# A change to a kernel

A Trainium2 kernel in raw Bass. Each change is traced through the code before it is run; then its result is given, and at the end why.

## The inputs

From the reference program:

~~~python
kernel_name = 'mk_gnn_resnorm_d2_gnn_r8_e57a64'
~~~

The reference program's inputs, by name, type and shape:

~~~text
x: float32 [12500, 64]
src: int32 [400000]
dst: int32 [400000]
L0_gnn_W1: float32 [128, 64]
L0_gnn_b1: float32 [64]
L0_gnn_W2: float32 [64, 64]
L0_gnn_b2: float32 [64]
L1_gnn_W: float32 [64, 256]
L1_gnn_att_src: float32 [1, 4, 64]
L1_gnn_att_dst: float32 [1, 4, 64]
L1_gnn_bias: float32 [64]
~~~

## The kernel

This version passes the check below. Parts that the changes do not touch are left out, as marked.

~~~python
import concourse.bass as bass
from concourse import mybir
from contextlib import ExitStack
N, E, D, H = 12500, 400000, 64, 4
P = 128
NB = -(-N // P)
LAST = N - (NB - 1) * P
TG = 8
GE = TG * P
GS = 8
TS = TG * GS
NT = E // P
NG = -(-E // GE)
NS = -(-NG // GS)
G = NS * GS
T = G * TG
EP = T * P
XW = D + 1 + H
UW = H * (D + 1)
YW = UW + H + 1
BIG = 2.0 ** 100
STEPS = G + NB - 1
AHEAD = 2 * GS - 1
PAST = AHEAD + 1
BF = 3 * D
PADNODE = 1000000
NC = -(-NT // P)
RL = NT - (NC - 1) * P
NU = -(-NC // 4)
NCH = 7
BC = NB // NCH
PAIRS = NB // 2
FOURS = -(-NB // 4)
XCUT = [0, 32, 64, NB]
QCUT = [0, 32, 64, 80, NB]
EPS = 1e-5
def build(nc, x, src, dst, W1, b1, W2, b2, W, att_src, att_dst, bias, out, q_dram, x_dram, srcT_dram,
          dstT_dram, dst_dram):
    f32, i32, bf16 = mybir.dt.float32, mybir.dt.int32, mybir.dt.bfloat16
    ALU, ACT, AX = mybir.AluOpType, mybir.ActivationFunctionType, mybir.AxisListType
    ds = bass.ds
    ctx = ExitStack()
    with ctx:
        def sb(name, shape, dt=f32):
            return ctx.enter_context(nc.sbuf_tensor(name, shape, dt))
        def sem(name):
            return ctx.enter_context(nc.semaphore(name))
        state = sb("state", [P, NB * UW])
        big = sb("big", [P, 2 * TS * XW + NB * XW])
        x1 = big[:, 2 * TS * XW:].rearrange("p (b d) -> p b d", d=XW)
        Mx = x1[:, :, D + 1:XW]
        S = sb("S", [P, 5 * TG, P], bf16)
        ST = sb("ST", [P, TG, P], bf16)
        Y = sb("Y", [P, TG, YW])
        rowD = sb("rowD", [32, GE], i32)
        rowX = sb("rowX", [P, GE + 1])
        rowR = rowX[0:32, :]
        rowA = sb("rowA", [P, GE])
        rowF = rowA[0:32, :]
        idx = sb("idx", [P, 2, TS], i32)
        dstc = sb("dstc", [P, 2, TS])
        edgeM = sb("edgeM", [P, 2 * TS, H])
        edgeE = sb("edgeE", [P, 2 * TS, H + 1])
# ... lines 64 to 93 left out
        wf = max_flat[:, 0:2 * D].rearrange("p (a d) -> p a d", a=2)
# ... lines 95 to 100 left out
        pu = ctx.enter_context(nc.psum_tensor("pu", [P, 2 * 512], f32))
        ps = [ctx.enter_context(nc.psum_tensor(f"ps{i}", [P, 512], f32)) for i in range(6)]
# ... lines 103 to 109 left out
        g0r = big[:, 0:TS * BF].bitcast(bf16).rearrange("p (t d) -> p t d", d=BF)
        g1 = big[:, 0:2 * TS * XW].rearrange("p (t d) -> p t d", d=XW)
        h1 = Yf[:, 0:TG * D].rearrange("p (t d) -> p t d", d=D)
        az1 = Yf[:, TG * D:2 * TG * D].rearrange("p (t d) -> p t d", d=D)
        az2 = Yf[:, 2 * TG * D:3 * TG * D]
        h2 = ps[1][:, :]
        h2p = rowX[:, 0:3 * TG * D // 2].bitcast(bf16).rearrange("p (k c) -> p k c", k=3)
        h1T = rowA[:, 0:4 * P].rearrange("p (t e) -> p t e", e=P)
        Sf = S[:, 3 * TG:5 * TG, :].rearrange("p t n -> p (t n)").bitcast(f32).rearrange("p (t n) -> p t n", n=P)
        rows_i = big[:, 0:NC * P].bitcast(i32)
        rows_f = big[:, NC * P:2 * NC * P]
        srcT = big[:, 2 * NC * P:2 * NC * P + T].bitcast(i32)
        dstT = big[:, 2 * NC * P + T:2 * NC * P + 2 * T]
        ln_t = [big[:, c * BC * D:(c + 1) * BC * D].rearrange("p (b d) -> p b d", d=D) for c in range(2)]
        spare = 2 * NC * P + 2 * T
        stT = [big[0:D + 1, spare + 4 * P * k:spare + 4 * P * (k + 1)] for k in range(2)]
        res = [big[:, spare + 4 * P * k:spare + 4 * P * (k + 1)] for k in range(2, 4)]
        xT = [rowA[:, 0:BC // 2 * P], rowX[:, 0:BC // 2 * P]]
        o2 = [Yf[:, k * 512:(k + 1) * 512] for k in range(4)]
        names = "idb b2 b2in load clr wf pad cst idn b_ld bt rows_in rf rt rc q_out t_out d_out".split()
        s = {n: sem("s_" + n) for n in names}
        idx_in = [sem("idx_in0"), sem("idx_in1")]
        dst_in = [sem("dst_in0"), sem("dst_in1")]
        gath = [sem(f"gath{p}") for p in range(2)]
        slot = [[sem(f"slot{p}{r}") for r in range(GS)] for p in range(2)]
        ready = sem("ready")
        row_in = sem("row_in")
        fredge_flatd = sem("fredge_flatd")
        gdone = sem("gdone")
        LAGS = [{"rel": 0, "S": 0, "stp": 0, "sts": 0, "z0": 0, "z1": 0, "az0": 0,
# ... lines 140 to 144 left out
        L = [{n: sem(f"l{l}_{n}") for n in LAGS[l]} for l in range(2)]
        class Turn:
            def __init__(self, eng, l, sn, r=0, b=0, tail=-1):
                self.eng, self.l, self.sn, self.r, self.b, self.tail = eng, l, sn, r, b, tail
                self.values = {}
            def has(self, lag):
                return lag > self.tail
            def after(self, stage, back):
                if back not in self.values:
                    value = self.sn + (PAST + 1 - back)
                    self.values[back] = value if isinstance(value, int) else self.eng.snap(value)
                self.eng.wait_ge(L[self.l][stage], self.values[back])
        class Past:
            def __init__(self, eng, name, n, top):
                self.eng, self.top = eng, top
                self.regs = [eng.alloc_register(f"{name}{j}") for j in range(n)]
                for x in self.regs:
                    eng.reg_mov(x, 0)
            def back(self, n):
                return self.eng.snap(self.regs[n - 1], min_val=0, max_val=self.top)
            def push(self, value):
                for a, b in zip(self.regs[::-1], self.regs[-2::-1]):
                    self.eng.reg_mov(a, b)
                self.eng.reg_mov(self.regs[0], value)
        def tails(eng, l, turn):
            for k in range(max(LAGS[l].values())):
                turn(Turn(eng, l, STEPS + k, tail=k))
        def prime(eng, l, names):
            for n in names.split():
                eng.sem_inc(L[l][n], PAST - LAGS[l][n])
        spl = sem("split")
        clean = sem("clean")
        dvs = sem("sg_chain")
        sgp, sgv = sem("sg_pe"), sem("sg_dve")
# ... lines 179 to 182 left out
        vch = sem("dve_chain")
# ... lines 184 to 190 left out
        def supers(eng, body):
            with eng.Fori(0, NS // 2) as q:
                body(q * 2, q, 0)
                body(q * 2 + 1, q, 1)
            if NS % 2:
                body(NS - 1, NS // 2, 0)
        def apart(eng):
            eng.sem_inc(idle, 1)
        class Walk:
            def __init__(self, eng, name):
                self.eng = eng
                self.first, self.last, self.ahead = [eng.alloc_register(f"{name}_{x}") for x in ("first", "last", "ahead")]
                eng.reg_mov(self.first, 0)
                eng.reg_mov(self.last, self.block(AHEAD + 1))
                eng.reg_mov(self.ahead, 0)
            def block(self, at):
                return self.eng.value_load(Bt[0:1, ds(at, 1)], min_val=0, max_val=NB - 1)
            def steps(self, l, i, turn, arrive=None):
                eng = self.eng
                apart(eng)
# ... lines 211 to 224 left out
        def _(sp):
# ... lines 226 to 229 left out
            for k in range(3):
                top = min(XCUT[k + 1], NB - 1)
                sp.dma_start(x0[:, XCUT[k]:top, :], xr[:, XCUT[k]:top, :]).then_inc(x_in[k], 16)
            sp.wait_ge(s["clr"], 1)
            sp.dma_start(x0[0:LAST, NB - 1, :], x[(NB - 1) * P:N, :]).then_inc(x_in[2], 16)
            for h in range(2):
                sp.dma_start(w2d[h * D:(h + 1) * D, h * D:(h + 1) * D], W2[:, :]).then_inc(s["load"], 16)
            sp.dma_start(b2r[:, 0, 0:D], b2.rearrange("(a d) -> a d", a=1)).then_inc(s["load"], 16)
            for h in range(2):
                sp.dma_start(wsb[h * D:(h + 1) * D, :], W[:, :]).then_inc(s["load"], 16)
            sp.dma_start(biasb[:, :], bias.rearrange("(a d) -> a d", a=1).to_broadcast([P, D])).then_inc(s["load"], 16)
            sp.dma_start(attb[:, 0, :], att_src.rearrange("a h d -> a (h d)").to_broadcast([P, H * D])
                         ).then_inc(s["load"], 16)
            sp.dma_start(attb[:, 1, :], att_dst.rearrange("a h d -> a (h d)").to_broadcast([P, H * D])
                         ).then_inc(s["load"], 16)
            sp.dma_start(dst_dram[0:E].rearrange("(a c) -> a c", a=16),
                         dst.rearrange("(a c) -> a c", a=16)).then_inc(s["d_out"], 16)
            sp.wait_ge(s["pad"], 1)
            sp.dma_start(dst_dram[E:EP].rearrange("(a c) -> a c", a=2),
                         rowD[0:2, 0:(EP - E) // 2]).then_inc(s["d_out"], 16)
            def q_chunk(k):
                sp.wait_ge(tab0["v"], -(-QCUT[k + 1] // 4))
                sp.dma_start(q_dram.rearrange("(b p) d -> p b d", p=P)[:, QCUT[k]:QCUT[k + 1], :],
                             pq[:, 1, QCUT[k]:QCUT[k + 1], :, :].rearrange("p b k d -> p b (k d)")
                             ).then_inc(s["q_out"], 16)
            q_chunk(0)
            q_chunk(1)
            sp.wait_ge(s["rc"], NU)
            sp.dma_start(srcT_dram[:, :], srcT).then_inc(s["t_out"], 16)
            q_chunk(2)
            sp.wait_ge(s["b2"], 1)
            sp.dma_start(b2q[:, :], b2p[0:1, :, :]).then_inc(s["b2in"], 16)
            sp.wait_ge(s["rc"], 2 * NU)
            sp.dma_start(dstT_dram[:, :], dstT).then_inc(s["t_out"], 16)
            q_chunk(3)
            sp.wait_ge(s["t_out"], 32)
            def chunk(l, i, half):
                sp.wait_ge(gdone, i + (l * NS + 1))
                sp.dma_start(idx[:, half, :], srcT_dram[:, ds(i * TS, TS)]).then_inc(idx_in[half], 16)
                sp.wait_ge(fredge_flatd, i + (l * NS + 1))
                sp.dma_start(dstc[:, half, :], dstT_dram[:, ds(i * TS, TS)]).then_inc(dst_in[half], 16)
            def landed(q, half):
                apart(sp)
                for r in range(GS):
                    sp.wait_ge(slot[half][r], q * (16 * TG) + 16 * TG)
                    sp.sem_inc(ready, 1)
                sp.sem_inc(gdone, 1)
            for i in range(2):
                chunk(0, i, i)
            with sp.Fori(0, (NS - 2) // 2) as q:
                for half in range(2):
                    landed(q, half)
                    chunk(0, q * 2 + (half + 2), half)
            for i in range((NS - 2) // 2 * 2, NS):
                landed(i // 2, i % 2)
                if i + 2 < NS:
                    chunk(0, i + 2, i % 2)
            for c in range(NCH):
                sp.wait_ge(x1_ok, c + 1)
                sp.wait_ge(tab1["v"], c + 1)
                sp.dma_start(x_dram.rearrange("(b p) d -> p b d", p=P)[:, c * BC:(c + 1) * BC, :],
                             x1[:, c * BC:(c + 1) * BC, :]).then_inc(x_out, 16)
            def chunk1(i, q, half):
                chunk(1, i, half)
                sp.wait_ge(sgv, i * 4 + 1)
                for h in range(H):
                    sp.dma_start(rowD[h * GS:(h + 1) * GS, :],
                                 dst_dram[ds(i * (GS * GE), GS * GE)].rearrange("(g e) -> g e", g=GS)
                                 ).then_inc(row_in, 16)
            sp.wait_ge(s["d_out"], 32)
            supers(sp, chunk1)
            sp.wait_ge(L[1]["y1"], STEPS + PAST)
            for h in range(H):
                sp.dma_start(wf[(h % 2) * D:(h % 2 + 1) * D, h // 2, :], W[:, h * D:(h + 1) * D]
                             ).then_inc(s["wf"], 16)
            for c in range(NCH):
                sp.wait_ge(normed, NCH + c + 1)
                top = min((c + 1) * BC, NB - 1)
                sp.dma_start(out[c * BC * P:top * P, :].rearrange("(b p) d -> p b d", p=P),
# ... lines 309 to 312 left out
        def _(pool):
            nc.gpsimd.iota(iotaf[:, :], [[1, P]], base=0, channel_multiplier=0,
                           allow_small_or_imprecise_dtypes=True).then_inc(s["cst"], 1)
            nc.gpsimd.iota(blk[:, :], [[P, NB]], base=0, channel_multiplier=0,
                           allow_small_or_imprecise_dtypes=True).then_inc(s["cst"], 1)
            nc.gpsimd.memset(ident[:, :], 0.0).then_inc(s["idn"], 1)
            pool.wait_ge(s["idn"], 1)
            nc.gpsimd.affine_select(out=ident[:, :], in_=ident[:, :], compare_op=ALU.not_equal, fill=1.0,
                                    base=0, pattern=[[-1, P]], channel_multiplier=1).then_inc(s["idn"], 1)
            for l in range(2):
                if l == 0:
                    pool.wait_ge(s["q_out"], 16 * (len(QCUT) - 1))
                    pool.wait_ge(s["bt"], 2)
                    pool.wait_ge(s["t_out"], 32)
                else:
                    pool.wait_ge(x_out, 16 * NCH)
                def gathers(i, q, half):
                    n = q + 1 + (0 if l == 0 else (NS - NS // 2 if half == 0 else NS // 2))
                    pool.wait_ge(idx_in[half], n * 16)
                    def steps_before(r):
                        gone = pool.value_load(Bt[0:1, ds(i * GS + r, 1)], min_val=0, max_val=NB - 1)
                        return pool.snap(i * GS + gone + (r + PAST - AHEAD))
                    free = steps_before(0)
                    for r in range(GS):
                        pool.wait_ge(L[l]["y1" if l else "z1"], free)
                        apart(pool)
                        for t in range(r * TG, r * TG + TG):
                            o = (g1 if l else g0r)[:, half * TS + t, :]
                            nc.gpsimd.indirect_dma_start(
                                o, None, x_dram if l else q_dram,
                                bass.IndirectOffsetOnAxis(ap=idx[:, half, t:t + 1], axis=0)
                            ).then_inc(gath[half] if l else slot[half][r], 16)
                            if t % TG == TG - 1 and r < GS - 1:
                                free = steps_before(r + 1)
                supers(pool, gathers)
        @block.vector
        def _(dve):
            v = nc.vector
            count = [0]
            def link(ins):
                count[0] += 1
                ins.then_inc(vch, 1)
                dve.wait_ge(vch, count[0])
            link(v.memset(x0[:, NB - 1, :], 0.0))
            link(v.memset(onesb[:, :], 1.0))
            link(v.memset(w2d[:, :], 0.0))
            v.memset(w1[D:D + 1, D:2 * D], 0.0).then_inc(s["clr"], 1)
            v.memset(rowD[:, :], PADNODE).then_inc(s["pad"], 1)
            for k in range(2):
                link(v.memset(stT[k][D:D + 1, :], 1.0))
            link(v.memset(va2[:, :], 0.0))
            link(v.memset(S[:, :, :], 0.0))
            dve.sem_inc(sgv, 1)
            link(v.memset(srcT[:, NT:T], 0))
            link(v.memset(dstT[:, NT:T], float(PADNODE)))
            dve.wait_ge(s["b_ld"], 16)
            v.memset(Bt[0:1, 0:AHEAD], 0).then_inc(s["bt"], 1)
            link(v.tensor_scalar(Bt[0:1, AHEAD:AHEAD + NG], Bt[0:1, AHEAD:AHEAD + NG], 7, None, ALU.arith_shift_right))
            v.memset(Bt[0:1, AHEAD + NG:AHEAD + G + 2], NB - 1).then_inc(s["bt"], 1)
            dve.wait_ge(s["cst"], 2)
            dve.wait_ge(s["idn"], 2)
            link(v.tensor_copy(iotas[0][:, :], iotaf[:, :]))
            v.tensor_copy(identb[:, :], ident[:, :]).then_inc(s["idb"], 1)
            dve.wait_ge(w1_in, 48)
            v.tensor_tensor(w1[0:D, 0:D], w1[0:D, 0:D], w1[0:D, D:2 * D], ALU.subtract).then_inc(w1_ok, 1)
            def rows(k):
                dve.wait_ge(s["rows_in"], 32 * (k + 1))
                if k:
                    dve.wait_ge(s["rt"], NU)
                link(v.tensor_copy(rows_f[:, 0:(NC - 1) * P], rows_i[:, 0:(NC - 1) * P]))
                v.tensor_copy(rows_f[0:RL, (NC - 1) * P:NC * P],
                              rows_i[0:RL, (NC - 1) * P:NC * P]).then_inc(s["rf"], 1)
            def weights():
                dve.wait_ge(s["load"], 8 * 16)
                for k in range(2):
                    link(v.tensor_tensor(attb[:, k, :], attb[:, k, :], wsb[:, :], ALU.mult))
# ... lines 389 to 396 left out
                link(v.tensor_copy(b2p[:, 1, :], b2r[:, 1, :]))
                v.tensor_tensor(b2p[:, 2, :], b2r[:, 1, :], b2p[:, 1, :], ALU.subtract).then_inc(s["b2"], 1)
            def four(ap, n):
                return ap[:, 0:n * P].rearrange("p (b x d) -> p x b d", x=2, d=D)
# ... lines 401 to 419 left out
            def hv(ap, h):
                return ap[:, h * 4:(h + 1) * 4, :]
            def places(k, half):
                k.after("S", 1)
                v.tensor_scalar(rel[:, :], dstc[:, half, ds(k.r * TG, TG)], blk[:, ds(k.b, 1)], None,
                                ALU.subtract).then_inc(L[k.l]["rel"], 1)
            def onehot(k, buf):
                k.after("rel", 0)
                v.tensor_tensor(S[:, ds(buf, TG), :], iotas[k.l][:, :].unsqueeze(1).to_broadcast([P, TG, P]),
                                rel[:, :].unsqueeze(2).to_broadcast([P, TG, P]),
                                ALU.is_equal).then_inc(L[k.l]["S"], 1)
            blocks = Past(dve, "block", 4, NB - 1)
            def turn0(half):
                m = L[0]
                def turn(k):
                    if k.has(4):
                        k.after("U", 4)
                        k.after("acc", 5)
                        v.tensor_reduce(usum[:, :], ps[6][:, 0:BF].rearrange("p (k d) -> p d k", k=3),
                                        AX.X, ALU.add).then_inc(m["us"], 1)
                    if k.has(3):
                        k.after("mid", 3)
                        v.tensor_tensor(h2p[:, 2, :], h2, h2p[:, 1, :], ALU.subtract).then_inc(m["lo"], 1)
                    if k.has(0):
                        places(k, half)
                        onehot(k, (k.sn % 4) * TG)
                        k.peek()
                    elif k.has(3):
                        k.after("lo", 3)
                    if k.has(4):
                        b = blocks.back(4 - max(k.tail, 0))
                        k.after("us", 4)
                        v.tensor_tensor(x0[:, ds(b, 1), :], x0[:, ds(b, 1), :], usum[:, :].unsqueeze(1),
                                        ALU.add).then_inc(m["acc"], 1)
                    if k.has(1):
                        for h in range(2):
                            k.after(f"az{h}", 1)
                            v.tensor_tensor(hv(h1, h), ps[4 + h][:, 0:256].rearrange("p (t d) -> p t d", d=D),
                                            hv(az1, h), ALU.max).then_inc(m[f"h{h}"], 1)
                    if k.has(2):
                        k.after("az2", 2)
                        k.after("lo", 3)
                        v.tensor_tensor(h2, ps[7][:, :], az2, ALU.max).then_inc(m["h2"], 1)
                        k.after("hi", 2)
                        v.tensor_tensor(h2, h2, h2p[:, 0, :], ALU.subtract).then_inc(m["rest"], 1)
                    if k.has(0):
                        blocks.push(k.b)
                return turn
            walk0 = Walk(dve, "walk0")
            def steps0(i, q, half):
                dve.wait_ge(dst_in[half], (q + 1) * 16)
                walk0.steps(0, i, turn0(half))
                dve.sem_inc(fredge_flatd, 1)
            prime(dve, 0, "rel S h0 h1 h2 rest lo us acc")
            dve.sem_inc(fredge_flatd, 2)
            dve.wait_ge(s["rc"], 2 * NU)
            for n in (1, 2, 4, 5, 6, 7):
                link(v.memset(ps[n][:, :], 0.0))
            link(v.memset(rowX[:, :], 0.0))
            dve.wait_ge(s["b2in"], 16)
            link(v.memset(Y[:, :, :], 0.0))
            dve.sem_inc(clean, 1)
            supers(dve, steps0)
            tails(dve, 0, turn0(0))
            dve.wait_ge(L[0]["acc"], STEPS + PAST)
            prime(dve, 1, "y1")
            link(v.memset(x1[:, :, D:D + 1], 1.0))
            def chunk_of(ap, c):
                return ap[:, c * BC:(c + 1) * BC]
            def centre(y, c, base):
                mm = mean[:, c * BC:(c + 1) * BC]
                link(v.tensor_reduce(mm, y, AX.X, ALU.add))
                link(v.tensor_scalar(mm, mm, 1.0 / D, None, ALU.mult))
                v.tensor_tensor(y, y, mm.unsqueeze(2).to_broadcast([P, BC, D]), ALU.subtract).then_inc(centred, 1)
            def spreads(c, base):
                vv = var[:, c * BC:(c + 1) * BC]
                dve.wait_ge(squared, base + c + 1)
                link(v.tensor_reduce(vv, ln_t[c % 2], AX.X, ALU.add))
                v.tensor_scalar(vv, vv, 1.0 / D, EPS, ALU.mult, ALU.add).then_inc(spread, 1)
            def scale(y, c, base):
                vv = var[:, c * BC:(c + 1) * BC]
                dve.wait_ge(rooted, base + c + 1)
                link(v.reciprocal(vv, vv))
                v.tensor_tensor(y, y, vv.unsqueeze(2).to_broadcast([P, BC, D]), ALU.mult).then_inc(normed, 1)
            def logits(c):
                dve.wait_ge(tab1["m"], c + 1)
                po = ps[6 + c % 2][:, 0:BC * 2 * H].rearrange("p (b e) -> p b e", e=2 * H)
                v.tensor_copy(adst[:, c * BC:(c + 1) * BC, :], po[:, :, H:2 * H])
                v.tensor_copy(x1[:, c * BC:(c + 1) * BC, D + 1:XW], po[:, :, 0:H]).then_inc(tab1["v"], 1)
# ... lines 509 to 535 left out
            link(v.memset(ps[2][:, :], 0.0))
            link(v.memset(ps[6][:, :], 0.0))
            link(v.memset(ps[7][:, :], 0.0))
            link(v.memset(Y[:, :, :], 0.0))
            link(v.memset(mnew[:, :], 0.0))
            link(v.memset(warm[:, :], 0.0))
            link(v.memset(wb[:, :, :], 0.0))
            link(v.memset(Tm[:, :, :], 0.0))
            link(v.memset(ee[:, :, :], 1.0))
            prime(dve, 1, "rel S adx zz lz dw y0 nz nl np mnew dd old acc")
            dve.sem_inc(clean, 1)
            def maxima(i, q, half):
                def lk(n, ins):
                    ins.then_inc(dvs, 1)
                    dve.wait_ge(dvs, i * 8 + n)
                dve.wait_ge(gath[half], q * (16 * TS) + 16 * TS)
                dve.sem_inc(gdone, 1)
                gt = g1[:, half * TS:(half + 1) * TS, D + 1:XW].rearrange("p (g j) h -> p j h g", j=TG)
                for h in range(H):
                    a = v.tensor_copy(edgeA[:, :, h * GS:(h + 1) * GS], gt[:, :, h, :])
                a.then_inc(sgv, 1)
                dve.wait_ge(row_in, i * (16 * H) + 16 * H)
                lk(1, v.tensor_tensor(rowR[:, 1:GE], rowD[:, 1:GE], rowD[:, 0:GE - 1], ALU.not_equal))
                lk(2, v.tensor_scalar(rowR[:, 1:GE], rowR[:, 1:GE], -BIG, None, ALU.mult))
                dve.wait_ge(sgp, i * 2 + 1)
                for h in range(2):
                    lk(3 + h, v.tensor_tensor_scan(rowF[:, h * 512:h * 512 + 512],
                                                   rowR[:, h * 512:h * 512 + 512], ps[3 + h][0:32, :],
                                                   -BIG if h == 0 else rowF[:, 511:512], ALU.add, ALU.max))
                rowM = rowD[:, :].bitcast(f32)
                v.tensor_tensor_scan(rowM[:, ::-1], rowR[:, 1:GE + 1][:, ::-1], rowF[:, ::-1],
                                     -BIG, ALU.add, ALU.max).then_inc(sgv, 1)
                dve.wait_ge(sgv, i * 4 + 3)
                v.tensor_scalar(rowF[0:GS, :], rowR[0:GS, 1:GE + 1], -1.0, None, ALU.is_lt).then_inc(sgv, 1)
                dve.wait_ge(sgp, i * 2 + 2)
                own = ds(half * TS, TS)
                pm = ps[3][:, 0:TG * 32].rearrange("p (j h g) -> p j h g", j=TG, h=H)
                for h in range(H):
                    a = v.tensor_copy(edgeM[:, own, h].rearrange("p (g j) -> p j g", j=TG), pm[:, :, h, :])
                lk(5, a)
                fl = ps[3][:, 256:256 + TG * GS].rearrange("p (j g) -> p j g", j=TG)
                lk(6, v.tensor_copy(edgeE[:, own, H].rearrange("p (g j) -> p j g", j=TG), fl))
                lk(7, v.tensor_tensor(edgeE[:, own, 0:H], edgeM[:, own, :],
                                      edgeE[:, own, H:H + 1].to_broadcast([P, TS, H]), ALU.mult))
                lk(8, v.tensor_scalar(edgeE[:, own, H].rearrange("p (g j) -> p j g", j=TG), fl, BIG, None,
                                      ALU.mult))
                dve.sem_inc(sgv, 1)
            tiles = Past(dve, "tile", 3, 2 * TS - TG)
            blocks1 = Past(dve, "blk", 5, NB - 1)
            def weigh(k, h, at):
                k.after(f"U{h}", 4)
                rows = slice(h * 4, h * 4 + 4)
                v.tensor_tensor(Y[:, rows, 0:UW].rearrange("p t (h d) -> p t h d", h=H),
                                g1[:, ds(at + h * 4, 4), 0:D + 1].unsqueeze(2).to_broadcast([P, 4, H, D + 1]),
                                wb[:, rows, :].unsqueeze(3).to_broadcast([P, 4, H, D + 1]),
                                ALU.mult).then_inc(L[1][f"y{h}"], 1)
            def turn1(half):
                m = L[1]
                def turn(k):
# ... lines 595 to 608 left out
                    if k.has(5):
                        k.after("old", 5)
                        k.after("tm", 5)
                        v.tensor_tensor(ab, ab, Tm[:, :, :], ALU.add).then_inc(m["acc"], 1)
                    if k.has(2):
                        here = tiles.back(2 - t)
                        zf = zz[:, :, :, :].rearrange("p a t h -> p (a t h)")
                        k.after("ad", 2)
                        v.tensor_reduce(adx[:, :, :],
                                        ps[2][:, 0:TG * 3 * H].rearrange("p (t k h) -> p t h k", k=3, h=H),
                                        AX.X, ALU.add).then_inc(m["adx"], 1)
                    if k.has(4):
                        b = blocks1.back(4 - t)
# ... lines 622 to 624 left out
                        v.tensor_tensor(nz[:, 0:1, :], ends[:, UW:UW + H].unsqueeze(1), adst[:, ds(b, 1), :],
                                        ALU.add).then_inc(m["nz"], 1)
                    if k.has(2):
                        k.after("adx", 2)
# ... lines 629 to 635 left out
                    if k.has(2):
                        k.after("zz", 2)
                        v.scalar_tensor_tensor(lz[:, :, :, :].rearrange("p a t h -> p (a t h)"), zf, 0.2, zf,
                                               ALU.mult, ALU.max).then_inc(m["lz"], 1)
                    if k.has(4):
                        k.after("nl", 4)
                        v.scalar_tensor_tensor(nz[:, 2, :], ends[:, UW + H:YW].to_broadcast([P, H]), -BIG,
                                               nz[:, 1, :], ALU.add, ALU.add).then_inc(m["np"], 1)
                    if k.has(2):
                        k.after("lz", 2)
# ... lines 646 to 663 left out
            def steps1(i, q, half):
                maxima(i, q, half)
                dve.wait_ge(dst_in[half], (q + 1 + (NS - NS // 2 if half == 0 else NS // 2)) * 16)
                walk1.steps(1, i, turn1(half))
                dve.sem_inc(fredge_flatd, 1)
# ... lines 669 to 674 left out
            def heads(j):
                if j >= 4:
                    dve.wait_ge(fin["tp"], j - 3)
                v.tensor_tensor(o2[j % 4].rearrange("p (b h d) -> p b h d", b=2, h=H), acc[:, j * 2:j * 2 + 2, :, 0:D],
                                Mx[:, j * 2:j * 2 + 2, :].unsqueeze(3).to_broadcast([P, 2, H, D]), ALU.mult
                                ).then_inc(fin["st"], 1)
            def residual(g):
                n = min(8, NB - g * 8)
                dve.wait_ge(fin["m"], g * 4 + n // 2)
                v.tensor_tensor(x1[:, g * 8:g * 8 + n, 0:D], x1[:, g * 8:g * 8 + n, 0:D],
                                ps[6 + g % 2][:, 0:n * D].rearrange("p (b d) -> p b d", d=D), ALU.add
                                ).then_inc(fin["v"], 1)
# ... lines 687 to 702 left out
        def _(pe):
            t_ = nc.tensor
            pe.wait_ge(s["idn"], 2)
            def index_rows(k, q):
                pe.wait_ge(s["rf"], k + 1)
                u = k * NU + q
                if u >= 2:
                    pe.wait_ge(s["rc"], u - 1)
                for c in range(q * 4, min(q * 4 + 4, NC)):
                    n = P if c < NC - 1 else RL
                    last = t_.transpose(ps[u % 2][:, c % 4 * P:c % 4 * P + n], rows_f[0:n, c * P:c * P + P],
                                        ident[0:n, 0:n])
                last.then_inc(s["rt"], 1)
            for k in range(FOURS + 1):
                if k < FOURS:
                    if k * 4 in XCUT:
                        pe.wait_ge(x_in[XCUT.index(k * 4)], 32 if XCUT.index(k * 4) == 2 else 16)
                    if k >= 2:
                        pe.wait_ge(tab0["tc"], k - 1)
# ... lines 722 to 740 left out
            def transposes(k, buf):
                k.after("S", 0)
                k.after("sts", 1)
                hot = S[:, ds(buf, TG), :]
                o = ps[0][:, :].bitcast(bf16)
                for t in range(TG):
                    last = t_.transpose(o[:, t * P:t * P + P], hot[:, t, :], identb[:, :])
                last.then_inc(L[k.l]["stp"], 1)
            def turn0(half):
                m = L[0]
                def turn(k):
                    if k.has(3):
                        buf = ((k.sn + 1) % 4) * TG
                        hot = S[:, ds(buf, TG), :]
                        k.after("lo", 3)
                        k.after("us", 4)
                        for t in range(TG):
                            last = t_.matmul(ps[6][:, 0:BF].rearrange("p (k d) -> p k d", k=3), hot[:, t, :],
                                             h2p[:, :, t * D:t * D + D], start=(t == 0), stop=(t == TG - 1))
                        last.then_inc(m["U"], 1)
                    if k.has(0):
                        transposes(k, (k.sn % 4) * TG)
                    if k.has(1):
                        k.after("hts", 2)
                        for h in range(2):
                            k.after(f"h{h}", 1)
                            for j in range(2):
                                last = t_.transpose(ps[2][:, (h * 2 + j) * P:(h * 2 + j) * P + P],
                                                    h1[:, h * 4 + 2 * j:h * 4 + 2 * j + 2, :]
                                                    .rearrange("p t d -> p (t d)"), ident[:, :])
                        last.then_inc(m["htp"], 1)
                    if k.has(0):
                        k.after("sts", 0)
                        for h in range(2):
                            for j in range(3):
                                t_.matmul(ps[4 + h][:, 0:256], identb[:, :],
                                          g0[:, ds(k.r * TG + (half * TS + 4 * h), 4), j, :], start=(j == 0),
                                          stop=False, skip_group_check=True)
                            for t in range(4):
                                for j in range(3):
                                    last = t_.matmul(ps[4 + h][:, t * D:t * D + D], ST[:, h * 4 + t, :],
                                                     pq[:, 0, ds(k.b, 1), j, :], start=False,
                                                     stop=(t == 3 and j == 2), skip_group_check=True)
                            last.then_inc(m[f"z{h}"], 1)
                        k.peek()
                    if k.has(1):
                        k.after("h2", 2)
                        t_.matmul(ps[7][:, :], onesb[:, :], b2q[:, :], start=True, stop=False,
                                  skip_group_check=True)
                        k.after("hts", 1)
                        for j in range(4):
                            last = t_.matmul(ps[7][:, j * P:j * P + P], h1T[:, j, :], w2d[:, :], start=False,
                                             stop=(j == 3), skip_group_check=True)
                        last.then_inc(m["z2"], 1)
                return turn
            walk0 = Walk(pe, "pe_walk0")
            def steps0(i, q, half):
                walk0.steps(0, i, turn0(half), lambda g: pe.wait_ge(ready, g + 1))
# ... lines 799 to 839 left out
            def sums(k, h):
                k.after(f"sf{h}", 3)
                k.after(f"y{h}", 3)
                bank = pu[:, ds(((k.sn + 1) % 2) * 512, YW)]
                for t in range(h * 4, h * 4 + 4):
                    last = t_.matmul(bank, Sf[:, t, :], Y[:, t, :], start=(t == 0), stop=(t == 7))
                last.then_inc(L[1][f"U{h}"], 1)
# ... lines 847 to 871 left out
            def steps1(i, q, half):
                turns(i)
                walk1.steps(1, i, turn)
# ... lines 875 to 898 left out
        def _(act):
# ... lines 900 to 903 left out
            def rows(k):
                a = (src, dst)[k]
                if k:
                    act.wait_ge(s["rf"], 1)
                act.dma_start(rows_i[:, 0:(NC - 1) * P].rearrange("p (c e) -> p c e", e=P),
                              a[0:(NC - 1) * P * P].rearrange("(c p e) -> p c e", p=P, e=P)
                              ).then_inc(s["rows_in"], 16)
                act.dma_start(rows_i[0:RL, (NC - 1) * P:NC * P],
                              a[(NC - 1) * P * P:E].rearrange("(p e) -> p e", e=P)).then_inc(s["rows_in"], 16)
            def index_rows(k, q):
                act.wait_ge(s["rt"], k * NU + q + 1)
                n = min(4 * P, NT - q * 4 * P)
                a_.copy((srcT, dstT)[k][:, q * 4 * P:q * 4 * P + n], ps[(k * NU + q) % 2][:, 0:n]
                        ).then_inc(s["rc"], 1)
            def four(ap, n):
                return ap[:, 0:n * P].rearrange("p (b x d) -> p x b d", x=2, d=D)
            for k in range(FOURS + 2):
# ... lines 921 to 942 left out
                if 18 <= k < 18 + NU:
                    index_rows(1, k - 18)
            act.wait_ge(s["bt"], 2)
            def to_sbuf(k):
                k.after("stp", 0)
                a_.copy(ST[:, :, :], ps[0][:, :].bitcast(bf16).rearrange("p (t n) -> p t n", t=TG)
                        ).then_inc(L[k.l]["sts"], 1)
            def turn0(k):
                m = L[0]
                if k.has(0):
                    to_sbuf(k)
                if k.has(2):
                    k.after("U", 3)
                    k.after("h2", 2)
                    a_.copy(h2p[:, 0, :], h2).then_inc(m["hi"], 1)
                if k.has(1):
                    k.after("htp", 1)
                    a_.copy(h1T[:, :, :], ps[2][:, :].rearrange("p (t n) -> p t n", t=4)).then_inc(m["hts"], 1)
                if k.has(2):
                    k.after("rest", 2)
                    a_.copy(h2p[:, 1, :], h2).then_inc(m["mid"], 1)
                if k.has(0):
                    for h in range(2):
                        k.after(f"z{h}", 0)
                        a_.mul(az1[:, h * 4:h * 4 + 4, :],
                               ps[4 + h][:, 0:256].rearrange("p (t d) -> p t d", d=D), 0.01
                               ).then_inc(m[f"az{h}"], 1)
                        k.peek()
                if k.has(1):
                    k.after("z2", 1)
                    a_.mul(az2, ps[7][:, :], 0.01).then_inc(m["az2"], 1)
            walk0 = Walk(act, "act_walk0")
            def steps0(i, q, half):
                walk0.steps(0, i, turn0)
# ... lines 977 to 980 left out
            def square(y, c, base):
                act.wait_ge(centred, base + c + 1)
                if c >= 2:
                    act.wait_ge(spread, base + c - 1)
                a_.activation(ln_t[c % 2], y, ACT.Square).then_inc(squared, 1)
            def root(c, base):
                vv = var[:, c * BC:(c + 1) * BC]
                act.wait_ge(spread, base + c + 1)
                a_.activation(vv, vv, ACT.Sqrt).then_inc(rooted, 1)
# ... lines 990 to 1004 left out
            def ends(k, h, back):
                k.after(f"U{h}", back + 1)
                at = act_tiles.back(back - max(k.tail, 0))
                a_.copy(Y[:, h * 4:h * 4 + 4, UW:YW], edgeE[:, ds(at + h * 4, 4), :])
                a_.copy(Sf[:, h * 4:h * 4 + 4, :], S[:, ds(((k.sn + (3 - back)) % 3) * TG + 4 * h, 4), :]
                        ).then_inc(L[1][f"sf{h}"], 1)
            def turn1(half):
                m = L[1]
                def turn(k):
# ... lines 1014 to 1025 left out
                    if k.has(4):
                        k.after("dd", 4)
                        a_.activation(ee[:, :, :], dd[:, :, :], ACT.Exp).then_inc(m["e"], 1)
                        b = act_blocks.back(4 - max(k.tail, 0))
                        a_.copy(Mx[:, ds(b, 1), :], mnew[:, :].unsqueeze(1)).then_inc(m["mb"], 1)
                        k.after("e", 4)
                        for h in range(H):
# ... lines 1033 to 1042 left out
            def steps1(i, q, half):
                a_.activation(warm[:, 1:2], warm[:, 0:1], ACT.Exp)
                walk1.steps(1, i, turn1(half))
            prime(act, 1, "sts w sf0 sf1 e mb tm")
            act.wait_ge(clean, 2)
            act.wait_ge(sgv, 5)
            supers(act, steps1)
            tails(act, 1, turn1(0))
# ... lines 1051 to 1063 left out
_IN = ["x", "src", "dst", "L0_gnn_W1", "L0_gnn_b1", "L0_gnn_W2", "L0_gnn_b2", "L1_gnn_W", "L1_gnn_att_src",
       "L1_gnn_att_dst", "L1_gnn_bias"]
def kernel(**inputs):
# ... lines 1067 to 1070 left out
    nc = _bacc.Bacc("TRN2", target_bir_lowering=False, num_devices=1)
    f32, i32 = _mybir.dt.float32, _mybir.dt.int32
    arrays, args = {}, []
    for name in _IN:
        a = _np.ascontiguousarray(inputs[name])
        arrays["in_" + name] = a
        args.append(nc.dram_tensor("in_" + name, a.shape, _mybir.dt.from_np(a.dtype), kind="ExternalInput").ap())
    args.append(nc.dram_tensor("out_0", (N, D), f32, kind="ExternalOutput").ap())
    for name, shape, dt in (("q_dram", (NB * P, BF), _mybir.dt.bfloat16), ("x_dram", (NB * P, XW), f32),
                            ("srcT_dram", (P, T), i32), ("dstT_dram", (P, T), f32), ("dst_dram", (EP,), i32)):
        args.append(nc.dram_tensor(name, shape, dt, kind="Internal").ap())
    build(nc, *args)
    r = _run(nc, [arrays], core_ids=[0])
    return r.results[0]["out_0"]
~~~

## The check

Each version is built for the chip and then run in the instruction-level simulator with its race detector on. The run must end, and the outputs must be finite and agree with the reference within bounds. A version can fail by a data race, a semaphore race, a deadlock, NaN or inf, wrong values, a read of memory that it has not written, or a refusal by the build. The simulator fills memory that was never written with NaN and refuses most reads of bytes that still belong to an earlier tile.

## Change 1, to the kernel above

~~~diff
--- before.py
+++ after.py
@@ -35,7 +35,7 @@
 QCUT = [0, 32, 64, 80, NB]
 EPS = 1e-5
 def build(nc, x, src, dst, W1, b1, W2, b2, W, att_src, att_dst, bias, out, q_dram, x_dram, srcT_dram,
-          dstT_dram, dst_dram):
+          dstT_dram, flag_dram):
     f32, i32, bf16 = mybir.dt.float32, mybir.dt.int32, mybir.dt.bfloat16
     ALU, ACT, AX = mybir.AluOpType, mybir.ActivationFunctionType, mybir.AxisListType
     ds = bass.ds
@@ -116,6 +116,8 @@
         h2p = rowX[:, 0:3 * TG * D // 2].bitcast(bf16).rearrange("p (k c) -> p k c", k=3)
         h1T = rowA[:, 0:4 * P].rearrange("p (t e) -> p t e", e=P)
         Sf = S[:, 3 * TG:5 * TG, :].rearrange("p t n -> p (t n)").bitcast(f32).rearrange("p (t n) -> p t n", n=P)
+        FLAGS = E // P
+        edges = big[:, 2 * TS * (BF // 2):2 * TS * (BF // 2) + FLAGS + 1]
         rows_i = big[:, 0:NC * P].bitcast(i32)
         rows_f = big[:, NC * P:2 * NC * P]
         srcT = big[:, 2 * NC * P:2 * NC * P + T].bitcast(i32)
@@ -126,7 +128,7 @@
         res = [big[:, spare + 4 * P * k:spare + 4 * P * (k + 1)] for k in range(2, 4)]
         xT = [rowA[:, 0:BC // 2 * P], rowX[:, 0:BC // 2 * P]]
         o2 = [Yf[:, k * 512:(k + 1) * 512] for k in range(4)]
-        names = "idb b2 b2in load clr wf pad cst idn b_ld bt rows_in rf rt rc q_out t_out d_out".split()
+        names = "idb b2 b2in load clr wf pad cst idn b_ld bt rows_in rf rt rc q_out t_out flag_in flag flag_out".split()
         s = {n: sem("s_" + n) for n in names}
         idx_in = [sem("idx_in0"), sem("idx_in1")]
         dst_in = [sem("dst_in0"), sem("dst_in1")]
@@ -242,11 +244,6 @@
                          ).then_inc(s["load"], 16)
             sp.dma_start(attb[:, 1, :], att_dst.rearrange("a h d -> a (h d)").to_broadcast([P, H * D])
                          ).then_inc(s["load"], 16)
-            sp.dma_start(dst_dram[0:E].rearrange("(a c) -> a c", a=16),
-                         dst.rearrange("(a c) -> a c", a=16)).then_inc(s["d_out"], 16)
-            sp.wait_ge(s["pad"], 1)
-            sp.dma_start(dst_dram[E:EP].rearrange("(a c) -> a c", a=2),
-                         rowD[0:2, 0:(EP - E) // 2]).then_inc(s["d_out"], 16)
             def q_chunk(k):
                 sp.wait_ge(tab0["v"], -(-QCUT[k + 1] // 4))
                 sp.dma_start(q_dram.rearrange("(b p) d -> p b d", p=P)[:, QCUT[k]:QCUT[k + 1], :],
@@ -263,6 +260,14 @@
             sp.dma_start(dstT_dram[:, :], dstT).then_inc(s["t_out"], 16)
             q_chunk(3)
             sp.wait_ge(s["t_out"], 32)
+            at = dst.rearrange("(p c) -> p c", p=P)
+            whole = edges.bitcast(i32)
+            sp.dma_start(whole[:, 1:FLAGS + 1], at).then_inc(s["flag_in"], 16)
+            sp.wait_ge(s["pad"], 1)
+            with nc.allow_non_contiguous_dma(reason="one destination per row"):
+                sp.dma_start(whole[1:P, 0:1], at[0:P - 1, FLAGS - 1:FLAGS]).then_inc(s["flag_in"], 16)
+            sp.dma_start(flag_dram[E:EP].rearrange("(a c) -> a c", a=2),
+                         rowD[0:2, 0:(EP - E) // 2].bitcast(f32)).then_inc(s["flag_out"], 16)
             def chunk(l, i, half):
                 sp.wait_ge(gdone, i + (l * NS + 1))
                 sp.dma_start(idx[:, half, :], srcT_dram[:, ds(i * TS, TS)]).then_inc(idx_in[half], 16)
@@ -276,6 +281,8 @@
                 sp.sem_inc(gdone, 1)
             for i in range(2):
                 chunk(0, i, i)
+            sp.wait_ge(s["flag"], 1)
+            sp.dma_start(flag_dram[0:E].rearrange("(p c) -> p c", p=P), edges[:, 0:FLAGS]).then_inc(s["flag_out"], 16)
             with sp.Fori(0, (NS - 2) // 2) as q:
                 for half in range(2):
                     landed(q, half)
@@ -293,10 +300,10 @@
                 chunk(1, i, half)
                 sp.wait_ge(sgv, i * 4 + 1)
                 for h in range(H):
-                    sp.dma_start(rowD[h * GS:(h + 1) * GS, :],
-                                 dst_dram[ds(i * (GS * GE), GS * GE)].rearrange("(g e) -> g e", g=GS)
+                    sp.dma_start(rowR[h * GS:(h + 1) * GS, 1:GE],
+                                 flag_dram[ds(i * (GS * GE), GS * GE)].rearrange("(g e) -> g e", g=GS)[:, 1:GE]
                                  ).then_inc(row_in, 16)
-            sp.wait_ge(s["d_out"], 32)
+            sp.wait_ge(s["flag_out"], 32)
             supers(sp, chunk1)
             sp.wait_ge(L[1]["y1"], STEPS + PAST)
             for h in range(H):
@@ -357,12 +364,11 @@
             link(v.memset(onesb[:, :], 1.0))
             link(v.memset(w2d[:, :], 0.0))
             v.memset(w1[D:D + 1, D:2 * D], 0.0).then_inc(s["clr"], 1)
-            v.memset(rowD[:, :], PADNODE).then_inc(s["pad"], 1)
+            v.memset(rowD[:, :].bitcast(f32), -BIG).then_inc(s["pad"], 1)
             for k in range(2):
                 link(v.memset(stT[k][D:D + 1, :], 1.0))
             link(v.memset(va2[:, :], 0.0))
             link(v.memset(S[:, :, :], 0.0))
-            dve.sem_inc(sgv, 1)
             link(v.memset(srcT[:, NT:T], 0))
             link(v.memset(dstT[:, NT:T], float(PADNODE)))
             dve.wait_ge(s["b_ld"], 16)
@@ -479,10 +485,17 @@
             dve.wait_ge(s["b2in"], 16)
             link(v.memset(Y[:, :, :], 0.0))
             dve.sem_inc(clean, 1)
+            whole = edges.bitcast(i32)
+            dve.wait_ge(s["t_out"], 32)
+            link(v.memset(whole[0:1, 0:1], -1))
+            dve.wait_ge(s["flag_in"], 32)
+            link(v.tensor_tensor(edges[:, 0:FLAGS], whole[:, 1:FLAGS + 1], whole[:, 0:FLAGS], ALU.not_equal))
+            v.tensor_scalar(edges[:, 0:FLAGS], edges[:, 0:FLAGS], -BIG, None, ALU.mult).then_inc(s["flag"], 1)
             supers(dve, steps0)
             tails(dve, 0, turn0(0))
             dve.wait_ge(L[0]["acc"], STEPS + PAST)
             prime(dve, 1, "y1")
+            dve.wait_ge(s["flag_out"], 32)
             link(v.memset(x1[:, :, D:D + 1], 1.0))
             def chunk_of(ap, c):
                 return ap[:, c * BC:(c + 1) * BC]
@@ -542,12 +555,13 @@
             link(v.memset(wb[:, :, :], 0.0))
             link(v.memset(Tm[:, :, :], 0.0))
             link(v.memset(ee[:, :, :], 1.0))
+            dve.sem_inc(sgv, 1)
             prime(dve, 1, "rel S adx zz lz dw y0 nz nl np mnew dd old acc")
             dve.sem_inc(clean, 1)
             def maxima(i, q, half):
                 def lk(n, ins):
                     ins.then_inc(dvs, 1)
-                    dve.wait_ge(dvs, i * 8 + n)
+                    dve.wait_ge(dvs, i * 7 + n)
                 dve.wait_ge(gath[half], q * (16 * TS) + 16 * TS)
                 dve.sem_inc(gdone, 1)
                 gt = g1[:, half * TS:(half + 1) * TS, D + 1:XW].rearrange("p (g j) h -> p j h g", j=TG)
@@ -555,29 +569,31 @@
                     a = v.tensor_copy(edgeA[:, :, h * GS:(h + 1) * GS], gt[:, :, h, :])
                 a.then_inc(sgv, 1)
                 dve.wait_ge(row_in, i * (16 * H) + 16 * H)
-                lk(1, v.tensor_tensor(rowR[:, 1:GE], rowD[:, 1:GE], rowD[:, 0:GE - 1], ALU.not_equal))
-                lk(2, v.tensor_scalar(rowR[:, 1:GE], rowR[:, 1:GE], -BIG, None, ALU.mult))
+                v.tensor_scalar(rowF[0:GS, :], rowR[0:GS, 1:GE + 1], -1.0, None, ALU.is_lt).then_inc(sgv, 1)
                 dve.wait_ge(sgp, i * 2 + 1)
+                pf = [ps[3][0:32, :], ps[4][0:32, :]]
                 for h in range(2):
-                    lk(3 + h, v.tensor_tensor_scan(rowF[:, h * 512:h * 512 + 512],
-                                                   rowR[:, h * 512:h * 512 + 512], ps[3 + h][0:32, :],
-                                                   -BIG if h == 0 else rowF[:, 511:512], ALU.add, ALU.max))
+                    lk(1 + h, v.tensor_tensor_scan(pf[h], rowR[:, h * 512:h * 512 + 512], pf[h],
+                                                   -BIG if h == 0 else pf[0][:, 511:512], ALU.add, ALU.max))
                 rowM = rowD[:, :].bitcast(f32)
-                v.tensor_tensor_scan(rowM[:, ::-1], rowR[:, 1:GE + 1][:, ::-1], rowF[:, ::-1],
-                                     -BIG, ALU.add, ALU.max).then_inc(sgv, 1)
-                dve.wait_ge(sgv, i * 4 + 3)
-                v.tensor_scalar(rowF[0:GS, :], rowR[0:GS, 1:GE + 1], -1.0, None, ALU.is_lt).then_inc(sgv, 1)
+                for h in (1, 0):
+                    a = v.tensor_tensor_scan(rowM[:, h * 512:h * 512 + 512][:, ::-1],
+                                             rowR[:, h * 512 + 1:h * 512 + 513][:, ::-1], pf[h][:, ::-1],
+                                             -BIG if h == 1 else rowM[:, 512:513], ALU.add, ALU.max)
+                    if h:
+                        lk(3, a)
+                a.then_inc(sgv, 1)
                 dve.wait_ge(sgp, i * 2 + 2)
                 own = ds(half * TS, TS)
                 pm = ps[3][:, 0:TG * 32].rearrange("p (j h g) -> p j h g", j=TG, h=H)
                 for h in range(H):
                     a = v.tensor_copy(edgeM[:, own, h].rearrange("p (g j) -> p j g", j=TG), pm[:, :, h, :])
-                lk(5, a)
+                lk(4, a)
                 fl = ps[3][:, 256:256 + TG * GS].rearrange("p (j g) -> p j g", j=TG)
-                lk(6, v.tensor_copy(edgeE[:, own, H].rearrange("p (g j) -> p j g", j=TG), fl))
-                lk(7, v.tensor_tensor(edgeE[:, own, 0:H], edgeM[:, own, :],
+                lk(5, v.tensor_copy(edgeE[:, own, H].rearrange("p (g j) -> p j g", j=TG), fl))
+                lk(6, v.tensor_tensor(edgeE[:, own, 0:H], edgeM[:, own, :],
                                       edgeE[:, own, H:H + 1].to_broadcast([P, TS, H]), ALU.mult))
-                lk(8, v.tensor_scalar(edgeE[:, own, H].rearrange("p (g j) -> p j g", j=TG), fl, BIG, None,
+                lk(7, v.tensor_scalar(edgeE[:, own, H].rearrange("p (g j) -> p j g", j=TG), fl, BIG, None,
                                       ALU.mult))
                 dve.sem_inc(sgv, 1)
             tiles = Past(dve, "tile", 3, 2 * TS - TG)
@@ -1077,7 +1093,7 @@
         args.append(nc.dram_tensor("in_" + name, a.shape, _mybir.dt.from_np(a.dtype), kind="ExternalInput").ap())
     args.append(nc.dram_tensor("out_0", (N, D), f32, kind="ExternalOutput").ap())
     for name, shape, dt in (("q_dram", (NB * P, BF), _mybir.dt.bfloat16), ("x_dram", (NB * P, XW), f32),
-                            ("srcT_dram", (P, T), i32), ("dstT_dram", (P, T), f32), ("dst_dram", (EP,), i32)):
+                            ("srcT_dram", (P, T), i32), ("dstT_dram", (P, T), f32), ("flag_dram", (EP,), f32)):
         args.append(nc.dram_tensor(name, shape, dt, kind="Internal").ap())
     build(nc, *args)
     r = _run(nc, [arrays], core_ids=[0])
~~~

### Trace

1. Hunks in order.
 - The signature and argument list replace `dst_dram` (i32) by `flag_dram` (f32, EP).
 - New view `edges` of `big`, with FLAGS = 3125.
 - Semaphore `d_out` goes; `flag_in`, `flag`, `flag_out` come.
 - SP drops the two `dst_dram` copies. It loads `whole`, stores the pad flags from `rowD`, and later stores `edges`.
 - `chunk1` loads `rowR[.., 1:GE]` instead of `rowD`, after `flag_out` 32.
 - DVE: `rowD` memset becomes -BIG; the first `sem_inc(sgv, 1)` moves to before `prime(dve, 1, ...)`; flags are computed before layer 0; a `flag_out` wait precedes the `x1` memset.
 - `maxima`: seven `lk` steps, the is_lt moved first, forward scans in place in `ps[3]`, `ps[4]`, the backward scan split in two.

2. Space of `edges`. `big` has 2*64*69 + 98*69 = 15594 columns. `edges` starts at 128*96 = 12288 and ends at 12288+3126 = 15414, inside. `g0r` covers columns 0 to 64*192 = 12288, so layer 0 gathers end exactly where `edges` begins. No allocation grows.

3. Who still uses columns 12288 to 15414 when `whole` is loaded? `dstT` is 9536 to 12672, and the two stT and two res buffers run from 12672 to 14720. The `dstT` copy to DRAM is covered by SP's `sp.wait_ge(s["t_out"], 32)`, just before the load. For stT and res, `q_chunk(3)` has waited `tab0["v"]` at ceil(98/4) = 25, all FOURS. Their individual uses are partly left out, but that is the table's last count. DVE's memset of `whole[0:1, 0:1]` lies on a `dstT` column and waits for `t_out` 32 itself.

4. Does layer 0 write `x1` over `edges`? The first printed writer is the memset of `x1[:, :, D:D + 1]`, after `dve.wait_ge(s["flag_out"], 32)`. `ln_t` ends at column 1792. The layer 0 accumulation goes to `x0`; an `x0` inside `big` from column 8832 would collide with the gathers already, and `state` has 25480 columns. The `flag_out` wait closes it.

5. Contents. `whole[p, c+1]` = dst[3125p+c]; `whole[p, 0]` for p ≥ 1 = dst[3125(p-1)+3124]; partition 0 gets -1. The two loads total `flag_in` 32, which DVE awaits, and the memset is linked. So every byte read is written, and the DMA and memset touch different partitions. The not_equal writes column c while reading c and c+1. The Trainium skill warns of partial overlap in 2-port modes, but gives tensor_tensor no such mode, and 4-byte data runs at 1x: ascending order is safe. The in-place multiply overlaps exactly and is preceded by a link. Node numbers are below 2^24, so the compare is exact.

6. DRAM layout. `edges[p, c]` goes to flag_dram[3125p+c], edge order. Group g, column j ≥ 1 reads flag 1024g+j, which is the old comparison of columns j and j-1. Columns 0 and GE of `rowR` were not written by the old `maxima` either, and are still outside the DMA's 1:GE; whatever fills them is in left out lines and untouched by the diff.

7. Pad. 1408 elements as 2 rows of 704, all -BIG in f32. Old pad flags were 0 after the first; now each pad edge is its own segment. Can this alter values? Pad destinations are 1e6 in `dstT`, so their one-hot columns are 0 and BIG times 0 is 0. Each pad edge's maximum is its own source value, finite. No change for real nodes: the flag at edge 400000 still separates them.

8. Deadlock of the prologue? SP issues both flag loads and the pad store after `pad` 1, then `chunk(0,0,0)` and `chunk(0,1,1)`, whose `fredge_flatd` needs 1 and 2: DVE incremented it by 2 before its `rc` wait. DVE then needs `b2in`, `t_out`, `flag_in`, all issued earlier by SP. SP waits `flag` 1, stores, enters its loop; DVE enters layer 0 with `dst_in` already requested. No cycle.

9. `sgv` values. Start 1. For i=0: edgeA 2, is_lt 3, last scan 4, final `sem_inc` 5. For i=24 the same four give 98 to 101; for i=48, 194 to 197. `act.wait_ge(sgv, 5)` keeps its meaning. `chunk1` of i waits 4i+1, after the preceding `maxima`. Its rowR reads are complete: is_lt and the last scan are counted in it, and the other scans are awaited by `lk`. For i=0 the moved increment follows linked memsets after the tables that use `rowX`, so the new DMA does not hit `h2p` or `xT`.

10. `row_in`: four DMAs per i, waited at 64i+64, the full total before any next issue. `dvs`: `lk` 1, 2, 3, then 4 to 7, seven per trip, matching `i * 7 + n`.

11. Forward scans. `pf[h]` is one PSUM tensor input with an SBUF `rowR` input; the initial `pf[0][:, 511:512]` is a pointer scalar, which the Trainium skill's PSUM page does not count. Output is fp32. All start at partition 0. h=0 is awaited before h=1. In and out are the same addresses in order.

12. Backward scan. h=1 writes 1023 down to 512 with flags 1024 down to 513, `lk(3)` waits, and h=0 starts from `rowM[:, 512:513]`, with flags 512 down to 1. This equals the old single scan. `rowM` in `rowD`: the pad store was awaited through `flag_out`, and the preceding PE read ended by `sgp`.

13. Is the earlier is_lt write to `rowF` safe? PE's read of the preceding trip ended at `sgp` 2(i-1)+2, awaited by DVE. If `edgeA` shared `rowA`, the write would precede `sgp` 2i+1; its declaration is left out and nothing printed shows sharing.

14. PE in `turns` is left out. Value 4i+3 formerly meant the backward scan and now means is_lt; 4i+4 still means both are done. DVE's own removed wait accounts for the old 4i+3: the old is_lt overwrote the `rowF` the scan had read, a hazard now gone since scans use PSUM. A PE wait at 4i+4 stays sound, `ps[3]` included, because the last reader of `pf[0]` gives that count. Nothing printed shows a PE wait at 4i+3.

15. Weighing: no fault follows from printed lines. The riskiest access is the swapped pair of `sgv` increments, with `rowM` and `ps[3]` behind it, closed by `a.then_inc(sgv, 1)` on the last scan if PE waits for the pair. The overlay `edges` is closed by the `t_out` and `flag_out` waits. The forecast is a pass, with a race as the residual risk.

Verdict before the run: it passes the check (chance of passing: 83 in 100).

### Result

The version passed the check. It also gave the right result on a Trainium2 chip.

## Why change 1 passed

A near version failed with a data race:

~~~text
RaceCondition: Single-core race (core 0)
WRITE(big) without proper synchronization with prior op READ(big) that updates s_t_out to 32, but this WRITE only waited on s_t_out >= 0. The prior op is SDMA packets on HWDGE queue of SP (qSPDynamicHW) engines 0,1,2,3,4,5,6,7,8,9,10,11,12,13,14,15 (#18 on engine 0).
Prior Instruction I-79 :  SP DMACopy wait:S[s_rc]>=14 out=[dt.float32@dstT_dram_set:[[3136, 128], [1, 3136]]] in=[dt.float32@big_set+9536:[[15594, 128], [1, 3136]]] queue=qSPDynamicHW mode=Copy oob_is_err=True cce_op=AluOpType.bypass single_packet=False ant_dge_precooked=True  update:S[s_t_out]+=16
[cut]
~~~

From that version to this one:

~~~diff
--- before.py
+++ after.py
@@ -487,4 +487,5 @@
             dve.sem_inc(clean, 1)
             whole = edges.bitcast(i32)
+            dve.wait_ge(s["t_out"], 32)
             link(v.memset(whole[0:1, 0:1], -1))
             dve.wait_ge(s["flag_in"], 32)
~~~

`edges` overlays bytes that `dstT` still owns. `dstT` is columns 9536 to 12672 of `big`, and `edges` starts at 12288. The first DVE write through `edges` is `link(v.memset(whole[0:1, 0:1], -1))`, on column 12288.

DVE's earlier waits do not cover SP's copy of `dstT` to DRAM. `dve.wait_ge(s["rc"], 2 * NU)` (14) only shows that `dstT` was filled, and the `b2in` DMA is issued before that copy. `dve.wait_ge(s["t_out"], 32)` makes the memset wait until both table copies have completed.

The near version lacks exactly this line. Its message names the read of `big_set+9536` by I-79, which raises `s_t_out`, and a later write that waited only on `s_t_out >= 0`. The part of the message shown does not print the write, but the memset is the only DVE write that this wait newly orders behind the copy.

The DVE ops after `flag_in` 32 were covered in both versions, since SP issues those loads only after its own `t_out` wait. The rule comes from the message and the Trainium skill's DMA page: of the values of a DMA's completion count, only the full one shows that the DMA is done with its bytes; a partial one does not.

The trace in hindsight. The forecast was right. Step 3 decided it, with the overlap at 12288 and the `t_out` wait before the memset; step 15 repeats it, though it ranks the `sgv` swap as riskier.

Step 5 is false in "the DMA and memset touch different partitions". The load into `whole[:, 1:FLAGS + 1]` includes partition 0; it is disjoint from the memset by column (1 to 3125 against 0). Only the column 0 load, into `whole[1:P, 0:1]`, avoids that partition.

Step 8 is false in saying that SP issues both flag loads after `pad` 1. The load into `whole[:, 1:FLAGS + 1]` stands before `sp.wait_ge(s["pad"], 1)`; only the column 0 load and the pad store follow it. The conclusion of no cycle does not depend on this.

Step 13 rests on the left-out declaration of `edgeA`. Steps 12 and 14 rest on PE's waits in the left-out `turns`. The pass settles these for the checker, and the chip run gave the right result.

To carry over. When a new buffer overlays one that a DMA still reads, find the first write on each engine, even a one-element memset, and check that it is ordered behind that DMA's full completion count, by its own engine's wait or through another engine that waited. A wait that shows the old buffer was filled does not cover its reader.
